# A change to a kernel

A Trainium2 kernel in raw Bass. Each change is traced through the code before it is run; then its result is given, and at the end why.

## The kernel

This version passes the check below. Parts that the changes do not touch are left out, as marked.

~~~python
from contextlib import ExitStack
import concourse.bass as bass
from concourse import mybir
F32 = mybir.dt.float32
F32R = mybir.dt.float32r
BF16 = mybir.dt.bfloat16
I32 = mybir.dt.int32
ALU = mybir.AluOpType
ACT = mybir.ActivationFunctionType
AX_X = mybir.AxisListType.X
P = 128
NEG = -1e30
LN_EPS = 1e-5
CLIP_EPS = 1e-5
QMAX = 127.0
ROUND = 12582912.0
XB_SLOT = 24
EXP_SLOT = 8
GELU_SLOT = 22
CENTRE_SLOT = (23, 23, 25, 27)
NORM_SLOT = (24, 26, 28, 30)
ROUND_SLOT = (25, 27, 29, 31)
TURN_SLOT = (28, 30, 32, 34)
TAKE_SLOT = (29, 31, 33, 35)
FFN0_SLOT = (30, 32, 34, 36)
END = 39
FIRST_SLOTS = (*((n,) for n in range(33)), (33, 34), (35, 36), (37, 38))
FFN_AT = (5, 7, 8)
LOW_DVE = (0, 1, 2, 6, 8, 14, 15, 21, 22, 31, 32, 34, 37)
LAG = 6
LAST_LAG = 3
RING = 6
EXPERTS_BEFORE = 3
HIGH_PRE = {3: (0, 1, 2, 3, 4, 5), 8: (6,), 22: (7, 8)}
LOW_PE = {3: (0,), 9: (1, 2, 3, 4, 5, 6), 19: (7, 8)}
LOW_TAKE = {7: (0,), 9: (1, 2, 3, 4), 21: (5, 6), 23: (7, 8)}
SPLIT_FIRST = {0: (3, 0), 1: (3, 1), 2: (3, 2), 3: (4, 0), 4: (4, 1), 5: (4, 2), 7: (5, 0), 9: (5, 1), 11: (5, 2),
               13: (6, 0), 15: (6, 1), 17: (6, 2), 19: (7, 0), 20: (7, 1), 21: (7, 2), 24: (8, 0), 26: (8, 1),
               28: (8, 2)}
def at_least(eng, sem, value):
    if isinstance(value, int) and value <= 0:
        return
    eng.wait_ge(sem, value)
def build(nc, x, itok, fside, sgate, c_w1, c_b1, c_v, ln1_g, ln1_b, w1, b1, ln2_g, ln2_b, w2, b2,
          Wg, Wu, Wd, Sg, Su, Sd, w_gate, w_up, w_down, out):
    B, S, D = x.shape
    A = c_w1.shape[1]
    H = w1.shape[0]
    E, _, F = Wg.shape
    H1 = w_gate.shape[0]
    NX = E + 1
    NB = 2
    TT = NB * S
    NBLK = TT // P
    LB = S // P
    NT = B * S // TT
    FC = F // P
    HC = H // P
    GC = H1 // P
    NE = NX * FC
    WC = 3 * F
    assert D == P and TT == 512 and F == 512 and H == 512
    EXPERTS = [("expert", c) for c in range(NE)]
    MIDDLE = list(EXPERTS)
    for c, at in enumerate(FFN_AT):
        MIDDLE.insert(at, ("ffn", c))
    FFN = [("ffn", c) for c in range(GC)]
    SEQ = [EXPERTS] + [MIDDLE] * (NT - 2) + [EXPERTS + FFN] + [FFN]
    BASE = [sum(len(q) for q in SEQ[:t]) for t in range(NT + 2)]
    CHUNKS = BASE[NT + 1]
    TILE_OF = [t for t in range(NT + 1) for _ in SEQ[t]]
    def group(g):
        t = TILE_OF[g]
        kind, c = SEQ[t][g - BASE[t]]
        return (t, c // FC) if kind == "expert" else (t - 1, "ffn")
    FIRST_OF, LAST_OF = {}, {}
    for g in range(CHUNKS):
        FIRST_OF.setdefault(group(g), g)
        LAST_OF[group(g)] = g
    BANK = {k: 1 if k == (NT - 2, "ffn") else 0 if k[1] == "ffn" else k[1] % 2 for k in FIRST_OF}
    TAKEN = {k: n + 1 for n, k in enumerate(sorted(LAST_OF, key=LAST_OF.get))}
    def bank_free(k):
        earlier = [q for q in FIRST_OF if BANK[q] == BANK[k] and FIRST_OF[q] < FIRST_OF[k]]
        return TAKEN[max(earlier, key=FIRST_OF.get)] if earlier else 0
    DUE = []
    for g in range(BASE[NT]):
        t = TILE_OF[g]
        p = g - BASE[t]
        due = p - (LAST_LAG if t == NT - 1 else LAG)
        if t < NT - 1 and p >= EXP_SLOT + 2:
            due = max(due, EXP_SLOT - 1)
        if t < NT - 1 and p >= GELU_SLOT + 1:
            due = max(due, GELU_SLOT - 1)
        DUE.append(BASE[t] + (-2 if p == 0 and t > 0 else max(due, -1)))
    low_dve_first = [p for p in LOW_DVE if p < NE - GC] + [p - GC for p in LOW_DVE if p >= NE]
    def by_dve(g):
        t = TILE_OF[g]
        return g - BASE[t] in (low_dve_first if t == 0 else LOW_DVE)
    masked = ((0, 0, P), (0, S, 2 * S), (1, 0, S), (1, S + P, 2 * S), (2, 0, P), (2, S + P, 2 * S))
    assert LB == 2
    x_tiles = x.rearrange("b (l p) d -> p (b l) d", p=P)
    out_tiles = out.rearrange("b (l p) d -> p (b l) d", p=P)
    with ExitStack() as ctx:
        def sb(name, shape, dt=F32):
            return ctx.enter_context(nc.sbuf_tensor(name, shape, dt))
        def psum(name, shape, dt=F32):
            return ctx.enter_context(nc.psum_tensor(name, shape, dt))
        def sem(name):
            return ctx.enter_context(nc.semaphore(name))
        gate_ps = psum("gate_ps", [P, 2, TT])
        up_ps = psum("up_ps", [P, 2, TT])
        down_ps = psum("down_ps", [P, 2, TT])
        bank_a = psum("bank_a", [P, 512])
        bank_b = psum("bank_b", [P, 512])
        wx_hi = sb("wx_hi", [P, NX, WC], F32R)
        wx_lo = sb("wx_lo", [P, NX, WC], F32R)
        wf_hi = sb("wf_hi", [P, 3, H1], F32R)
        wf_lo = sb("wf_lo", [P, 3, H1], F32R)
        stage = sb("stage", [P, 2, WC])
        w1q = sb("w1q", [P, H], BF16)
# ... lines 121 to 174 left out
        xT = hid[:, 0, :]
        tanhT = hid[0:A, 1, :]
        srow = hid[0:NB, 0, 0:S]
        mrow = srow
        cmax = hid[0:NB, 0, S:2 * S]
        pT = hid[:, 2:4, :].rearrange("p b (l j) -> p b l j", l=LB)
        stats2 = sb("stats2", [P, NBLK, 6])
        mv2 = sb("mv2", [P, NBLK, 2])
        v2 = sb("v2", [P, NBLK])
        a2 = sb("a2", [P, NBLK])
        am2 = sb("am2", [P, 3, NBLK])
        rs2 = sb("rs2", [P, NBLK])
        q2 = sb("q2", [P, NBLK, H], BF16)
        q1 = q2[:, 0, :].rearrange("p (j d) -> p j d", j=NBLK)
        q1T = q2[:, 1, :]
        q2T = sb("q2T", [P, NBLK, HC * P], BF16)
        xb = xin[:, :, 0:D]
        x1_all = sb("x1_all", [P, NT * NBLK, D])
        xT_hi = sb("xT_hi", [P, TT], F32R)
        xT_lo = sb("xT_lo", [P, TT], F32R)
        w12 = x1_all[:, NBLK:3 * NBLK, :].rearrange("p (n c) d -> p n (c d)", n=2)
        silu = sb("silu", [P, 3, TT])
        wf_raw = silu[:, :, 0:H1]
        prod = silu
        h_hi = sb("h_hi", [P, RING, TT], F32R)
        h_lo = sb("h_lo", [P, RING, TT], F32R)
        acc = sb("acc", [P, TT])
        neg_f32 = acc[0:NB, 0:NB * P].rearrange("p (b q) -> p b q", b=NB)
        y_hi = sb("y_hi", [P, TT], F32R)
        y_lo = sb("y_lo", [P, TT], F32R)
        small_in = sem("small_in")
        cw_in = sem("cw_in")
        ln1_in = sem("ln1_in")
        w12_in = sem("w12_in")
        wf_in = sem("wf_in")
        first_in = sem("first_in")
        raw_in = [[sem(f"raw_in{n}_{part}") for part in range(3)] for n in range(2)]
        const_ok = sem("const_ok")
        scal_ok = sem("scal_ok")
        wsum_ok = sem("wsum_ok")
        wmean_ok = sem("wmean_ok")
        wq_ok = sem("wq_ok")
        wqT_ok = sem("wqT_ok")
        wqT_read = sem("wqT_read")
# ... lines 219 to 281 left out
        gate_ok = sem("gate_ok")
        up_ok = sem("up_ok")
        silu_ok = sem("silu_ok")
        prod_ok = sem("prod_ok")
        hi_ok = sem("hi_ok")
        lo_dve_ok = sem("lo_dve_ok")
        lo_pool_ok = sem("lo_pool_ok")
# ... lines 289 to 292 left out
        stored = sem("stored")
        def low_done(g):
            mine = sum(by_dve(n) == by_dve(g) for n in range(g + 1))
            return (lo_dve_ok if by_dve(g) else lo_pool_ok), mine
        def slots_at(t, pos):
            return FIRST_SLOTS[pos] if t == 0 else (pos,)
        def low_bank(n):
            return (gate_ps[:, 0, :], gate_ps[:, 1, :], up_ps[:, 0, :])[n % 3]
        ffn1_ps = (up_ps[:, 1, 0:H1], down_ps[:, 0, 0:H1], down_ps[:, 1, 0:H1])
        block = ctx.enter_context(nc.Block())
        def expert_dma(eng, e, part):
            st = stage[:, e % 2, part * F:(part + 1) * F]
            src = ((Wg, Wu, Wd)[part][e] if e < E else (Sg, Su, Sd)[part])
            if part == 2:
                st, src = st.rearrange("p (c d) -> p c d", c=FC), src.rearrange("(c p) d -> p c d", p=P)
            eng.dma_start(st, src).then_inc(raw_in[e % 2][part], 16)
        def expert_split(eng, e, parts=3):
            eng.wait_ge(whi_ok, 3 * e + parts)
            eng.wait_ge(wlo_ok, 3 * e + parts)
        @block.sync
        def _(sp):
            def store_tile(t):
                sp.wait_ge(read_ok, TAKEN[t, "ffn"])
                rows = slice(t * NBLK, (t + 1) * NBLK)
                sp.dma_start(out_tiles[:, rows, :], x1_all[:, rows, :]).then_inc(stored, 16)
            def load_tile(t):
                sp.wait_ge(x1_ok, NBLK * t)
                sp.wait_ge(bar_ok, t)
                sp.dma_start(xin[:, :, 0:D], x_tiles[:, t * NBLK:(t + 1) * NBLK, :]).then_inc(x_in, 16)
                sp.dma_start(itok_r[:, :], itok[t * NB:(t + 1) * NB].rearrange("(b o) -> b o", o=1))\
                    .then_inc(itok_in, 16)
# ... lines 324 to 332 left out
            for n, wsrc in enumerate((w_gate, w_up)):
                sp.dma_start(wf_raw[:, n, :].bitcast(I32).rearrange("p (c d) -> p c d", c=GC),
                             wsrc.rearrange("(c p) d -> p c d", p=P)).then_inc(wf_in, 16)
            sp.dma_start(wf_raw[:, 2, :].bitcast(I32), w_down).then_inc(wf_in, 16)
            for dst, src in ((g1_bc, ln1_g), (be1_bc, ln1_b)):
                sp.dma_start(dst[:, :], src.partition_broadcast(P)).then_inc(ln1_in, 16)
# ... lines 339 to 356 left out
        def raw_count(e):
            return 16 * (e // 2 + 1)
        @block.gpsimd
        def _(pool):
# ... lines 361 to 394 left out
            def split_low(e, part):
                cols = slice(part * F, (part + 1) * F)
                pool.wait_ge(whi_ok, 3 * e + part + 1)
                pool.tensor_tensor(wx_lo[:, e, cols], stage[:, e % 2, cols], wx_hi[:, e, cols].bitcast(F32),
                                   ALU.subtract).then_inc(wlo_ok, 1)
            def layer0(slot, t):
                if slot == 1:
                    at_least(pool, itok_in, 16 * t + 16)
                    at_least(pool, mrow_ok, t)
                    pool.tensor_copy(kind_r[:, 2:3], itok_r[:, :]).then_inc(bar_step, 1)
                    at_least(pool, bar_step, 5 * t + 1)
                    pool.tensor_scalar(kind_r[:, 0:1], kind_r[:, 2:3], 0.0, None, ALU.is_equal)\
                        .then_inc(bar_step, 1)
                    pool.tensor_scalar(kind_r[:, 1:2], kind_r[:, 2:3], 1.0, None, ALU.is_equal)\
                        .then_inc(bar_step, 1)
                    at_least(pool, bar_step, 5 * t + 3)
                    pool.tensor_scalar(bar_r[:, 0:2], kind_r[:, 0:2], 1.0, -NEG, ALU.subtract, ALU.mult)\
                        .then_inc(bar_step, 1)
                    pool.tensor_tensor(kind_r[:, 3:4], kind_r[:, 0:1], kind_r[:, 1:2], ALU.add)\
                        .then_inc(bar_step, 1)
                    at_least(pool, bar_step, 5 * t + 5)
                    pool.tensor_scalar(bar_r[:, 2:3], kind_r[:, 3:4], NEG, None, ALU.mult).then_inc(bar_ok, 1)
                    at_least(pool, scal_ok, 6)
                    at_least(pool, diff_ok, NB * t)
                if slot in (2, 3, 4):
                    for n in (2 * slot - 4, 2 * slot - 3):
                        b, k = n // 3, n % 3
                        ins = pool.tensor_scalar(kind_id[:, b, k, :], ident_bf[:, :], kind_all[:, k, t * NB + b:t * NB + b + 1],
                                                 None, ALU.mult)
                    ins.then_inc(kind_ok, 1)
                if slot == 11:
                    pool.wait_ge(v1_step, 3 * t + 3)
                    at_least(pool, ln1_ok, t)
                    pool.tensor_tensor(v1[:, 3, :], v1[:, 2, :], half[:, :], ALU.pow).then_inc(rstd1_ok, 1)
                    pool.wait_ge(rstd1_ok, t + 1)
                    pool.tensor_tensor(a1[:, :], v1[:, 3, :], rden[:, :], ALU.mult).then_inc(a1_ok, 1)
                if slot == (14 if t == 0 else XB_SLOT):
                    at_least(pool, pool_ok, NB * t + NB)
                    pool.tensor_tensor(xb, xb, b2_bc[:, :].unsqueeze(1).to_broadcast([P, NBLK, D]), ALU.add)\
                        .then_inc(xb_ok, 1)
                if slot == 13:
                    at_least(pool, am1_step, 3 * t + 3)
                    at_least(pool, z_ok, NBLK * t)
                    at_least(pool, wmean_ok, 2)
                    pool.tensor_scalar(rs1[:, :], am1[:, 1, :], wdeq[:, 0:1], None, ALU.mult).then_inc(rs1_ok, 1)
                if slot == 22:
                    pool.wait_ge(v2_ok, t + 1)
                    at_least(pool, ln2_ok, NBLK * t)
                    pool.tensor_tensor(a2[:, :], v2[:, :], half[:, :], ALU.pow).then_inc(a2_ok, 1)
                if slot == 38:
                    at_least(pool, x1_ok, NBLK * t + NBLK)
                    pool.tensor_copy(x1_all[:, t * NBLK:(t + 1) * NBLK, :], x1[:, :, :]).then_inc(x1kept, 1)
            def low(g):
                pool.wait_ge(hi_ok, g + 1)
                pool.tensor_tensor(h_lo[:, g % RING, :], prod[:, g % 3, :], h_hi[:, g % RING, :].bitcast(F32),
                                   ALU.subtract).then_inc(lo_pool_ok, 1)
            def tile(t, ahead):
                for pos in range(len(SEQ[t])):
                    g = BASE[t] + pos
                    if g >= 1 and not by_dve(g - 1):
                        low(g - 1)
                    if ahead is not None:
                        for slot in slots_at(t, pos):
                            layer0(slot, ahead)
                    if t == 0 and pos in SPLIT_FIRST:
                        split_low(*SPLIT_FIRST[pos])
            for slot in range(END):
                if slot == 14:
                    pool.wait_ge(small_in, 16 * 6)
                layer0(slot, 0)
            for t in range(NT):
                tile(t, t + 1 if t + 1 < NT else None)
            for g in range(BASE[NT] - 1, CHUNKS):
                if not by_dve(g):
                    low(g)
        @block.scalar
        def _(act):
            def split_high(e, part):
                cols = slice(part * F, (part + 1) * F)
                act.wait_ge(raw_in[e % 2][part], raw_count(e))
                act.activation(wx_hi[:, e, cols], stage[:, e % 2, cols], ACT.Copy).then_inc(whi_ok, 1)
            def low_take(n):
                act.wait_ge(wlo_ps, n + 1)
                act.activation(wx_lo[:, n // 3, (n % 3) * F:(n % 3 + 1) * F], low_bank(n), ACT.Copy)\
                    .then_inc(wlo_ok, 1)
            def layer0(slot, t):
                if slot == 1:
                    act.wait_ge(xaT_ok, t + 1)
                    act.activation(xT[:, :], bank_a[:, :], ACT.Copy).then_inc(xT_ok, 1)
                if slot == 3:
                    act.wait_ge(attn_ok, t + 1)
                    act.activation(tanhT[:, :], bank_b[0:A, :], ACT.Tanh, bias=cb1[:, 0:1]).then_inc(tanh_ok, 1)
                if slot == 8:
                    act.wait_ge(scol_ok, t + 1)
                    for b in range(NB):
                        bank = (bank_a, bank_b)[b]
                        act.wait_ge(diff_ok, NB * t + b + 1)
                        for l in range(LB):
                            ins = act.activation(pT[:, b, l, :], bank[:, l * S:(l + 1) * S], ACT.Exp,
                                                 bias=scol[:, b * LB + l:b * LB + l + 1])
                        ins.then_inc(p_ok, 1)
                if slot == 14:
                    act.wait_ge(am1_step, 3 * t + 3)
                    for j in range(NBLK):
                        ins = act.activation(lnx[:, j, :], lnx[:, j, :], ACT.Identity, bias=magic[:, 0:1],
                                             scale=am1[:, 2, j:j + 1])
                    ins.then_inc(q1f_ok, 1)
                    act.wait_ge(q1f_ok, t + 1)
                    at_least(act, q2ps_ok, NBLK * t)
                    act.activation(q1[:, :, :], lnx[:, :, :], ACT.Identity, bias=magic[:, 1:2]).then_inc(q1_ok, 1)
                if slot == 16:
                    act.wait_ge(q1ps_ok, t + 1)
                    act.activation(q1T[:, :], bank_a[:, 0:TT // 2].bitcast(BF16), ACT.Copy).then_inc(q1T_ok, 1)
                if slot == GELU_SLOT:
                    for j in range(NBLK):
                        act.wait_ge(z_ok, NBLK * t + j + 1)
                        act.activation(hid[:, j, :], hid[:, j, :], ACT.Gelu).then_inc(gelu_ok, 1)
                for j in range(NBLK):
                    if slot == ROUND_SLOT[j]:
                        act.wait_ge(am2_step, 16 * t + 4 * j + 3)
                        act.activation(hid[:, j, :], hid[:, j, :], ACT.Identity, bias=magic[:, 0:1],
                                       scale=am2[:, 2, j:j + 1]).then_inc(q2f_ok, 1)
                        act.wait_ge(q2f_ok, NBLK * t + j + 1)
                        at_least(act, q2ps_ok, NBLK * (t - 1) + j + 1)
                        act.activation(q2[:, j, :], hid[:, j, :], ACT.Identity, bias=magic[:, 1:2])\
                            .then_inc(q2_ok, 1)
                    if slot == TAKE_SLOT[j]:
                        act.wait_ge(q2ps_ok, NBLK * t + j + 1)
                        act.activation(q2T[:, j, :], bank_b[:, 0:TT // 2].bitcast(BF16),
                                       ACT.Copy).then_inc(q2T_ok, 1)
                if slot == END:
                    act.wait_ge(x1T_ps, t + 1)
                    at_least(act, up_ok, BASE[t])
                    act.activation(xT_hi[:, :], bank_b[:, :], ACT.Copy).then_inc(xhi_ok, 1)
            def high(g):
                act.wait_ge(prod_ok, g + 1)
                at_least(act, down_ok, g - RING + 1)
                act.activation(h_hi[:, g % RING, :], prod[:, g % 3, :], ACT.Copy).then_inc(hi_ok, 1)
            def gate_silu(g):
                act.wait_ge(gate_ok, g + 1)
                if g >= 3:
                    act.wait_ge(*low_done(g - 3))
                act.activation(silu[:, g % 3, :], gate_ps[:, g % 2, :], ACT.Silu).then_inc(silu_ok, 1)
            def mixture_high(t):
                act.wait_ge(read_ok, TAKEN[t, NX - 1])
                act.wait_ge(up_ok, BASE[t + 1])
                act.activation(y_hi[:, :], acc[:, :], ACT.Copy).then_inc(yhi_ok, 1)
            def tile(t, ahead):
                for pos in range(len(SEQ[t])):
                    g = BASE[t] + pos
                    if pos >= 1:
                        high(g - 1)
                    if ahead is not None and pos == GELU_SLOT:
                        layer0(pos, ahead)
                    gate_silu(g)
                    if t > 0 and pos == 2:
                        mixture_high(t - 1)
                    if ahead is not None and pos != GELU_SLOT:
                        for slot in slots_at(t, pos):
                            layer0(slot, ahead)
                    if t == 0 and pos in SPLIT_FIRST:
                        split_high(*SPLIT_FIRST[pos])
                if ahead is not None:
                    layer0(END, ahead)
                high(BASE[t + 1] - 1)
            act.dma_start(cw1[:, :], c_w1).then_inc(cw_in, 16)
            act.dma_start(cb1[:, :], c_b1.rearrange("(a o) -> a o", o=1)).then_inc(first_in, 16)
            act.dma_start(vcol[:, :], c_v.rearrange("(a o) -> a o", o=1)).then_inc(first_in, 16)
            act.wait_ge(const_ok, 1)
            act.activation(warm[:, :], half[:, 0:1], ACT.Exp)
            act.wait_ge(const_ok, 9)
            act.activation(neg_sel[:, :, :], neg_f32, ACT.Copy).then_inc(neg_ok, 1)
            act.activation(neg_ident[:, :], ident[:, :], ACT.Copy, scale=-1.0).then_inc(neg_ok, 1)
            for slot in range(END + 1):
                if slot == 3:
                    act.wait_ge(first_in, 16 * 3)
                layer0(slot, 0)
                for n in LOW_TAKE.get(slot, ()):
                    low_take(n)
                for n in HIGH_PRE.get(slot, ()):
                    split_high(n // 3, n % 3)
                if slot == 22:
                    act.wait_ge(wfT_ok, 3)
                    for n in range(3):
                        ins = act.activation(wf_hi[:, n, :], ffn1_ps[n], ACT.Copy)
                    ins.then_inc(wfhi_ok, 1)
            for t in range(NT):
                tile(t, t + 1 if t + 1 < NT else None)
            mixture_high(NT - 1)
            for g in range(BASE[NT], CHUNKS):
                gate_silu(g)
                high(g)
        @block.vector
        def _(dve):
            def kinds():
                dve.wait_ge(first_in, 16 * 3)
                dve.tensor_copy(itok_f[:, :], itok_bc[:, :]).then_inc(scal_ok, 2)
                dve.wait_ge(scal_ok, 2)
                for k in range(2):
                    dve.tensor_scalar(kind_all[:, k, :], itok_f[:, :], float(k), None, ALU.is_equal)\
                        .then_inc(scal_ok, 1)
                dve.wait_ge(scal_ok, 4)
                dve.tensor_scalar(kind_all[:, 2, :], kind_all[:, 0, :], -1.0, 1.0, ALU.mult, ALU.add)\
                    .then_inc(scal_ok, 1)
                dve.wait_ge(scal_ok, 5)
                dve.tensor_tensor(kind_all[:, 2, :], kind_all[:, 2, :], kind_all[:, 1, :], ALU.subtract)\
                    .then_inc(scal_ok, 1)
            def counts():
                dve.wait_ge(const_ok, 21)
                dve.wait_ge(scal_ok, 6)
                dve.tensor_tensor(cnt_all[:, :, :], kind_all[:, 0, :].unsqueeze(2).to_broadcast([P, B, LB]),
                                  cnt_base[:, 0, :].unsqueeze(1).to_broadcast([P, B, LB]), ALU.mult)\
                    .then_inc(scal_ok, 1)
                for k in (1, 2):
                    dve.wait_ge(scal_ok, 5 + 2 * k)
                    dve.tensor_tensor(cnt_tmp[:, :, :], kind_all[:, k, :].unsqueeze(2).to_broadcast([P, B, LB]),
                                      cnt_base[:, k, :].unsqueeze(1).to_broadcast([P, B, LB]), ALU.mult)\
                        .then_inc(scal_ok, 1)
                    dve.wait_ge(scal_ok, 6 + 2 * k)
                    dve.tensor_tensor(cnt_all[:, :, :], cnt_all[:, :, :], cnt_tmp[:, :, :], ALU.add)\
                        .then_inc(scal_ok, 1)
            def mixture_scalars():
                dve.wait_ge(small_in, 16 * 6)
                dve.tensor_scalar(one_m_sg[:, :], sg_bc[:, :], -1.0, 1.0, ALU.mult, ALU.add).then_inc(scal_ok, 1)
                dve.tensor_copy(coef_all[:, :, E], sg_bc[:, :]).then_inc(scal_ok, 1)
                dve.wait_ge(scal_ok, 13)
                dve.tensor_tensor(coef_all[:, :, 0:E], fs_bc[:, :, :],
                                  one_m_sg[:, :].unsqueeze(2).to_broadcast([P, B, E]), ALU.mult)\
                    .then_inc(scal_ok, 1)
                dve.wait_ge(scal_ok, 14)
            def sum_weights():
                dve.wait_ge(w12_in, 32)
                for n in range(2):
                    ins = dve.tensor_reduce(absum[:, n:n + 1], w12[:, n, :], AX_X, ALU.add,
                                            apply_absolute_value=True)
                ins.then_inc(wsum_ok, 1)
            def quantise_weights():
                dve.wait_ge(wsum_ok, 2)
                dve.tensor_scalar(wdeq[:, :], down_ps[:, 1, 0:2], 1.0 / (H * D), CLIP_EPS, ALU.mult, ALU.max)\
                    .then_inc(wmean_ok, 1)
                dve.wait_ge(wmean_ok, 1)
# ... lines 636 to 638 left out
                for n in range(2):
                    dve.tensor_scalar(raw[:, n, :], raw[:, n, :], wscale[:, n:n + 1], 1.0, ALU.mult, ALU.min)\
                        .then_inc(wmean_ok, 1)
                for n in range(2):
                    dve.wait_ge(wmean_ok, 3 + n)
                    dve.tensor_scalar(raw[:, n, :], raw[:, n, :], -1.0, ROUND, ALU.max, ALU.add)\
                        .then_inc(wmean_ok, 1)
                for n in range(2):
                    dve.wait_ge(wmean_ok, 5 + n)
                    dve.tensor_scalar(q2[:, n, :], raw[:, n, :], ROUND, None, ALU.subtract).then_inc(wq_ok, 1)
            def transposed_quantised():
                dve.wait_ge(wqT_ok, 2)
                for n, dst in enumerate((w1q[:, :], w2q[:, :, :].rearrange("p c d -> p (c d)"))):
                    ins = dve.tensor_copy(dst, down_ps[:, 0, :].bitcast(BF16)[:, n * H:(n + 1) * H])
                ins.then_inc(wqT_read, 2)
            def dequantise_ffn1():
                dve.wait_ge(wf_in, 48)
                dve.tensor_scalar(wf_raw, wf_raw.bitcast(I32), 1.0 / 127.0, None, ALU.mult).then_inc(deq_ok, 1)
            def ffn1_low():
                dve.wait_ge(wfhi_ok, 1)
                for n in range(3):
                    ins = dve.tensor_tensor(wf_lo[:, n, :], ffn1_ps[n], wf_hi[:, n, :].bitcast(F32), ALU.subtract)
                ins.then_inc(wflo_ok, 1)
            def layer0(slot, t):
                if slot == 4:
                    dve.wait_ge(srow_ps, t + 1)
                    dve.tensor_copy(srow, bank_b[0:NB, 0:S]).then_inc(srow_ok, 1)
                    dve.wait_ge(srow_ok, t + 1)
                    dve.tensor_tensor_scan(pmax[:, 1:S + 1], srow, srow, NEG, ALU.max, ALU.max)
                    dve.tensor_tensor_scan(smax[:, 1:S + 1][:, ::-1], srow[:, ::-1], srow[:, ::-1], NEG,
                                           ALU.max, ALU.max).then_inc(scan_ok, 1)
                if slot == 5:
                    dve.wait_ge(scan_ok, t + 1)
                    dve.tensor_tensor(cmax, pmax[:, 0:S], smax[:, 2:S + 2], ALU.max).then_inc(max_step, 1)
                    dve.wait_ge(scol_ps, t + 1)
                    dve.tensor_copy(scol[:, :], bank_a[:, 0:NBLK]).then_inc(scol_ok, 1)
                    dve.wait_ge(bar_ok, t + 1)
                    dve.wait_ge(max_step, 3 * t + 1)
                    at_least(dve, diff_ok, NB * t)
                    dve.tensor_scalar(mrow, pmax[:, 1:S + 1], bar_r[:, 0:1], None, ALU.add)\
                        .then_inc(max_step, 1)
                if slot == 6:
                    dve.wait_ge(max_step, 3 * t + 2)
                    dve.scalar_tensor_tensor(out=mrow, in0=smax[:, 1:S + 1], scalar=bar_r[:, 1:2],
                                             in1=mrow, op0=ALU.add, op1=ALU.max).then_inc(max_step, 1)
                    dve.wait_ge(max_step, 3 * t + 3)
                    for dst in (mrow_hi[:, :], mrow):
                        ins = dve.scalar_tensor_tensor(out=dst, in0=cmax, scalar=bar_r[:, 2:3],
                                                       in1=mrow, op0=ALU.add, op1=ALU.max)
                    ins.then_inc(mrow_ok, 1)
                    dve.wait_ge(mrow_ok, t + 1)
# ... lines 690 to 693 left out
                if slot == 10:
                    dve.wait_ge(scal_ok, 11)
                    dve.wait_ge(pool_ok, NB * t + NB)
                    for b in range(NB):
                        ins = dve.tensor_tensor(
                            den[:, b * LB:(b + 1) * LB].unsqueeze(2),
                            (bank_a, bank_b)[b][:, 0:LB * (D + 1)].rearrange("p (j c) -> p j c", j=LB)[:, :, D:D + 1],
                            cnt_all[:, t * NB + b, :].unsqueeze(2), ALU.mult)
                    ins.then_inc(den_step, 1)
                    dve.wait_ge(den_step, 2 * t + 1)
# ... lines 704 to 707 left out
                if slot == 11:
# ... lines 709 to 713 left out
                    at_least(dve, rstd1_ok, t)
                    dve.tensor_tensor(v1[:, 0, :], mv[:, :, 1], rden[:, :], ALU.mult).then_inc(v1_step, 1)
                    dve.wait_ge(v1_step, 3 * t + 1)
                    dve.tensor_tensor(v1[:, 1, :], v1[:, 0, :], rden[:, :], ALU.mult).then_inc(v1_step, 1)
                    dve.wait_ge(v1_step, 3 * t + 2)
                    dve.tensor_scalar(v1[:, 2, :], v1[:, 1, :], LN_EPS, None, ALU.add).then_inc(v1_step, 1)
                    at_least(dve, x1kept, t)
                    at_least(dve, xhi_ok, t)
                    dve.wait_ge(ln1_in, 16 * 2)
                    for j in range(NBLK):
                        ins = dve.scalar_tensor_tensor(out=lnx[:, j, :], in0=pooled[j][:, 0:D], scalar=mv[:, j, 0:1],
                                                       in1=g1_bc[:, :], op0=ALU.subtract, op1=ALU.mult)
                    ins.then_inc(ln1_mid, 1)
                if slot == 12:
                    dve.wait_ge(a1_ok, t + 1)
                    dve.wait_ge(ln1_mid, t + 1)
                    for j in range(NBLK):
                        ins = dve.scalar_tensor_tensor(out=lnx[:, j, :], in0=lnx[:, j, :], scalar=a1[:, j:j + 1],
                                                       in1=be1_bc[:, :], op0=ALU.mult, op1=ALU.add)
                    ins.then_inc(ln1_ok, 1)
                if slot == 13:
                    dve.wait_ge(ln1_ok, t + 1)
                    at_least(dve, rs1_ok, t)
                    dve.tensor_reduce(am1[:, 0, :], lnx[:, :, :], AX_X, ALU.max, apply_absolute_value=True)\
                        .then_inc(am1_step, 1)
                    dve.wait_ge(am1_step, 3 * t + 1)
                    dve.tensor_scalar(am1[:, 1, :], am1[:, 0, :], CLIP_EPS, 1.0 / QMAX, ALU.max, ALU.mult)\
                        .then_inc(am1_step, 1)
                    dve.wait_ge(am1_step, 3 * t + 2)
                    dve.reciprocal(am1[:, 2, :], am1[:, 1, :]).then_inc(am1_step, 1)
                for j in range(NBLK):
                    if slot == (17, 18, 19, 20)[j]:
# ... lines 746 to 748 left out
                        dve.scalar_tensor_tensor(out=hid[:, j, :], in0=(bank_b, bank_a)[j % 2][:, :],
                                                 scalar=rs1[:, j:j + 1], in1=b1_bc[:, :], op0=ALU.mult,
                                                 op1=ALU.add).then_inc(z_ok, 1)
                for j in range(NBLK):
                    if slot == GELU_SLOT:
                        dve.wait_ge(gelu_ok, NBLK * t + j + 1)
                        ins = dve.bn_stats(stats2[:, j, :], hid[:, j, :])
                        if j == NBLK - 1:
                            ins.then_inc(bns2_ok, 1)
                if slot == GELU_SLOT:
                    at_least(dve, bns2_ok, t + 1)
                    for j in range(NBLK):
# ... lines 761 to 763 left out
                    at_least(dve, a2_ok, t)
                    dve.tensor_scalar(v2[:, :], mv2[:, :, 1], LN_EPS, None, ALU.add).then_inc(v2_ok, 1)
                for j in range(NBLK):
                    if slot == CENTRE_SLOT[j]:
                        dve.wait_ge(mv2_ok, t + 1)
                        dve.scalar_tensor_tensor(out=hid[:, j, :], in0=hid[:, j, :], scalar=mv2[:, j, 0:1],
                                                 in1=g2_bc[:, :], op0=ALU.subtract, op1=ALU.mult)\
                            .then_inc(centre_ok, 1)
                for j in range(NBLK):
                    if slot == NORM_SLOT[j]:
# ... lines 774 to 776 left out
                        dve.scalar_tensor_tensor(out=hid[:, j, :], in0=hid[:, j, :], scalar=a2[:, j:j + 1],
                                                 in1=be2_bc[:, :], op0=ALU.mult, op1=ALU.add).then_inc(ln2_ok, 1)
                        dve.wait_ge(ln2_ok, NBLK * t + j + 1)
                        dve.tensor_reduce(am2[:, 0, j:j + 1], hid[:, j, :], AX_X, ALU.max,
                                          apply_absolute_value=True).then_inc(am2_step, 1)
                        n = 16 * t + 4 * j
                        dve.wait_ge(am2_step, n + 1)
                        dve.tensor_scalar(am2[:, 1, j:j + 1], am2[:, 0, j:j + 1], CLIP_EPS, 1.0 / QMAX, ALU.max,
                                          ALU.mult).then_inc(am2_step, 1)
                        dve.wait_ge(am2_step, n + 2)
                        dve.reciprocal(am2[:, 2, j:j + 1], am2[:, 1, j:j + 1]).then_inc(am2_step, 1)
                        dve.tensor_scalar(rs2[:, j:j + 1], am2[:, 1, j:j + 1], wdeq[:, 1:2], None, ALU.mult)\
                            .then_inc(am2_step, 1)
                if slot == 37:
                    dve.wait_ge(ffn0_ok, NBLK * t + NBLK)
                    dve.wait_ge(am2_step, 16 * t + 16)
                    dve.wait_ge(xb_ok, t + 1)
                    for j in range(NBLK):
                        dve.scalar_tensor_tensor(out=x1[:, j, :], in0=bank_a[:, j * D:(j + 1) * D],
                                                 scalar=rs2[:, j:j + 1], in1=xb[:, j, :], op0=ALU.mult,
                                                 op1=ALU.add).then_inc(x1_ok, 1)
                if slot == END:
                    dve.wait_ge(xhi_ok, t + 1)
                    dve.tensor_tensor(xT_lo[:, :], bank_b[:, :], xT_hi[:, :].bitcast(F32), ALU.subtract)\
                        .then_inc(xlo_ok, 1)
            def low(g):
                dve.wait_ge(hi_ok, g + 1)
                dve.tensor_tensor(h_lo[:, g % RING, :], prod[:, g % 3, :], h_hi[:, g % RING, :].bitcast(F32),
                                  ALU.subtract).then_inc(lo_dve_ok, 1)
            def multiply(g):
                dve.wait_ge(silu_ok, g + 1)
                dve.wait_ge(up_ok, g + 1)
                dve.tensor_tensor(prod[:, g % 3, :], silu[:, g % 3, :], up_ps[:, g % 2, :], ALU.mult)\
                    .then_inc(prod_ok, 1)
            def mix(t, e):
                dve.wait_ge(down_ok, LAST_OF[t, e] + 1)
                if e == 0:
                    at_least(dve, yhi_ok, t)
                    at_least(dve, ylo_ok, t)
                at_least(dve, read_ok, TAKEN[t, e] - 1)
                for b in range(NB):
                    cols = slice(b * S, (b + 1) * S)
                    scalar = coef_all[:, t * NB + b, e:e + 1]
                    if e == 0:
                        ins = dve.tensor_scalar(acc[:, cols], down_ps[:, e % 2, cols], scalar, None, ALU.mult)
                    else:
                        ins = dve.scalar_tensor_tensor(out=acc[:, cols], in0=down_ps[:, e % 2, cols], scalar=scalar,
                                                       in1=acc[:, cols], op0=ALU.mult, op1=ALU.add)
                ins.then_inc(read_ok, 1)
            def mixture_low(t):
                dve.wait_ge(yhi_ok, t + 1)
                dve.tensor_tensor(y_lo[:, :], acc[:, :], y_hi[:, :].bitcast(F32), ALU.subtract).then_inc(ylo_ok, 1)
            def output(t):
                dve.wait_ge(down_ok, LAST_OF[t, "ffn"] + 1)
                dve.wait_ge(x1kept, t + 1)
                rows = x1_all[:, t * NBLK:(t + 1) * NBLK, :]
                dve.tensor_tensor(rows, down_ps[:, BANK[t, "ffn"], :].rearrange("p (j d) -> p j d", j=NBLK), rows,
                                  ALU.add).then_inc(read_ok, 1)
            def take(first, last):
                for k in sorted(TAKEN, key=TAKEN.get):
                    if first < LAST_OF[k] <= last:
                        (output(k[0]) if k[1] == "ffn" else mix(*k))
            def tile(t, ahead):
                for pos in range(len(SEQ[t])):
                    g = BASE[t] + pos
                    if g >= 2:
                        take(DUE[g - 2], DUE[g - 1])
                    if g >= 1 and by_dve(g - 1):
                        low(g - 1)
                    if ahead is not None and pos == GELU_SLOT:
                        layer0(pos, ahead)
                    multiply(g)
                    if t > 0 and pos == 3:
                        mixture_low(t - 1)
                    if ahead is not None and pos != GELU_SLOT:
                        for slot in slots_at(t, pos):
                            layer0(slot, ahead)
                if ahead is not None:
                    layer0(END, ahead)
            for slot in range(END + 1):
                if slot == 0:
                    kinds()
                    sum_weights()
                layer0(slot, 0)
                if slot == 6:
                    quantise_weights()
                    counts()
                if slot == 13:
                    transposed_quantised()
                    dequantise_ffn1()
                    mixture_scalars()
                if slot == NORM_SLOT[-1]:
                    ffn1_low()
            for t in range(NT):
                tile(t, t + 1 if t + 1 < NT else None)
            mix(NT - 1, NX - 1)
            mixture_low(NT - 1)
            output(NT - 2)
            for g in range(BASE[NT], CHUNKS):
                multiply(g)
                if by_dve(g):
                    low(g)
            output(NT - 1)
        @block.tensor
        def _(pe):
            def mean_weights():
                pe.wait_ge(wsum_ok, 1)
                pe.matmul(down_ps[:, 1, 0:2], ones[:, :], absum[:, :], start=True, stop=True).then_inc(wsum_ok, 1)
            def transpose_ffn0():
                pe.wait_ge(wq_ok, 2)
                for n in range(2):
                    bank = down_ps[:, 0, :].bitcast(BF16)[:, n * H:(n + 1) * H]
                    for c in range(HC):
                        ins = pe.transpose(bank[:, c * P:(c + 1) * P], q2[:, n, c * P:(c + 1) * P], ident_bf[:, :])
                    ins.then_inc(wqT_ok, 1)
            def transpose_ffn1():
                pe.wait_ge(deq_ok, 1)
                for n in range(3):
                    for c in range(GC):
                        ins = pe.transpose(ffn1_ps[n][:, c * P:(c + 1) * P], wf_raw[:, n, c * P:(c + 1) * P],
                                           ident[:, :])
                    ins.then_inc(wfT_ok, 1)
            def split_low(n):
                e, cols = n // 3, slice((n % 3) * F, (n % 3 + 1) * F)
                pe.wait_ge(raw_in[e % 2][n % 3], raw_count(e))
                at_least(pe, wlo_ok, n - 2)
                pe.matmul(low_bank(n), ident[:, :], stage[:, e % 2, cols], start=True, stop=False)
                pe.wait_ge(whi_ok, n + 1)
                pe.matmul(low_bank(n), neg_ident[:, :], wx_hi[:, e, cols], start=False, stop=True)\
                    .then_inc(wlo_ps, 1)
            def layer0(slot, t):
                if slot == 0:
                    pe.wait_ge(x_in, 16 * t + 16)
# ... lines 910 to 951 left out
                if slot == 16:
                    pe.wait_ge(q1_ok, t + 1)
                    for j in range(NBLK):
                        ins = pe.transpose(bank_a[:, 0:TT // 2].bitcast(BF16)[:, j * P:(j + 1) * P], q1[:, j, :],
                                           ident_bf[:, :])
                    ins.then_inc(q1ps_ok, 1)
# ... lines 958 to 987 left out
            def three(dst, w_hi, w_lo, m_hi, m_lo, first, last, shared=False):
                pe.matmul(dst, w_hi, m_hi, start=first, stop=False, skip_group_check=shared)
                pe.matmul(dst, w_hi, m_lo, start=False, stop=False, skip_group_check=shared)
                return pe.matmul(dst, w_lo, m_hi, start=False, stop=last, skip_group_check=shared)
            def gate_up(g):
# ... lines 993 to 1010 left out
                if kind == "expert" and c == 0:
                    pe.matmul(gate_ps[:, g % 2, :], w[0][0], m[0], start=True, stop=False)
                    pe.matmul(gate_ps[:, g % 2, :], w[0][1], m[0], start=False, stop=False)
                    pe.wait_ge(xlo_ok, t + 1)
                    pe.matmul(gate_ps[:, g % 2, :], w[0][0], m[1], start=False, stop=True).then_inc(gate_ok, 1)
                else:
                    three(gate_ps[:, g % 2, :], *w[0], *m, True, True).then_inc(gate_ok, 1)
                at_least(pe, prod_ok, g - 1)
                three(up_ps[:, g % 2, :], *w[1], *m, True, True).then_inc(up_ok, 1)
            def down(g):
                t = TILE_OF[g]
                kind, c = SEQ[t][g - BASE[t]]
                k = group(g)
                n = g % RING
                pe.wait_ge(hi_ok, g + 1)
                pe.wait_ge(*low_done(g))
                if g == FIRST_OF[k]:
                    at_least(pe, read_ok, bank_free(k))
# ... lines 1029 to 1041 left out
            def downs(first, last):
                for g in range(first, last + 1):
                    down(g)
            def tile(t, ahead):
                for pos in range(len(SEQ[t])):
                    g = BASE[t] + pos
                    since = DUE[g - 1] if g else -1
                    if t > 0 and pos == 0:
                        downs(since + 1, g - 3)
                        since = g - 3
                    gate_up(g)
                    downs(since + 1, DUE[g])
                    if ahead is not None:
                        for slot in slots_at(t, pos):
                            layer0(slot, ahead)
# ... lines 1057 to 1082 left out
_INS = ["x", "itok_B_0_2", "fside_Bx8_0", "condB_sharedgateprob", "L0_cond_W1", "L0_cond_b1", "L0_cond_v",
# ... lines 1084 to 1086 left out
def kernel(**inputs):
# ... lines 1088 to 1092 left out
    for name in _INS:
        a = np.ascontiguousarray(inputs[name])
        arrays[f"in_{name}"] = a
        args.append(nc.dram_tensor(f"in_{name}", a.shape, mybir.dt.from_np(a.dtype), kind="ExternalInput").ap())
    out = nc.dram_tensor("out_0", arrays["in_x"].shape, F32, kind="ExternalOutput").ap()
# ... lines 1098 to 1101 left out
~~~

## The check

Each version is built for the chip and then run in the instruction-level simulator with its race detector on. The run must end, and the outputs must be finite and agree with the reference within bounds. A version can fail by a data race, a semaphore race, a deadlock, NaN or inf, wrong values, a read of memory that it has not written, or a refusal by the build. The simulator fills memory that was never written with NaN and refuses most reads of bytes that still belong to an earlier tile. The race detector takes semaphore waits and drains, with what follows from them, as order. Queue order serves between TensorE's matmuls and transposes, except in the row-tile case below; on another engine it does not order a compute instruction's write after an earlier compute instruction's read, whatever the distance. It also counts as data races, when nothing orders them, two engines on one PSUM bank and 32-partition quadrant, reads included; two matmuls from different row tiles of one tiling mode into one bank and quadrant; and two Pool instructions in which different Q7 cores both read or both write the same 16 partitions, the cores being counted from each operand's start partition. A wait on an engine's compute instruction covers its earlier compute instructions. Most reads of SBUF or PSUM bytes last written under another tensor's name are refused, padding included.

## Change 1, to the kernel above

~~~diff
--- before.py
+++ after.py
@@ -27,9 +27,10 @@
 FIRST_SLOTS = (*((n,) for n in range(33)), (33, 34), (35, 36), (37, 38))
 FFN_AT = (5, 7, 8)
 LOW_DVE = (0, 1, 2, 6, 8, 14, 15, 21, 22, 31, 32, 34, 37)
-LAG = 6
+LAGS = {0: 2, 1: 3, 3: 4, 5: 5, 7: 6, 10: 3, 13: 4, 16: 5, 19: 6, 24: 3, 28: 4, 33: 5}
 LAST_LAG = 3
 RING = 6
+PRODS = 4
 EXPERTS_BEFORE = 3
 HIGH_PRE = {3: (0, 1, 2, 3, 4, 5), 8: (6,), 22: (7, 8)}
 LOW_PE = {3: (0,), 9: (1, 2, 3, 4, 5, 6), 19: (7, 8)}
@@ -86,12 +87,8 @@
     for g in range(BASE[NT]):
         t = TILE_OF[g]
         p = g - BASE[t]
-        due = p - (LAST_LAG if t == NT - 1 else LAG)
-        if t < NT - 1 and p >= EXP_SLOT + 2:
-            due = max(due, EXP_SLOT - 1)
-        if t < NT - 1 and p >= GELU_SLOT + 1:
-            due = max(due, GELU_SLOT - 1)
-        DUE.append(BASE[t] + (-2 if p == 0 and t > 0 else max(due, -1)))
+        lag = LAST_LAG if t == NT - 1 and p else LAGS[max(n for n in LAGS if n <= p)]
+        DUE.append(max(g - lag, DUE[-1] if DUE else -1))
     low_dve_first = [p for p in LOW_DVE if p < NE - GC] + [p - GC for p in LOW_DVE if p >= NE]
     def by_dve(g):
         t = TILE_OF[g]
@@ -193,8 +190,8 @@
         xT_hi = sb("xT_hi", [P, TT], F32R)
         xT_lo = sb("xT_lo", [P, TT], F32R)
         w12 = x1_all[:, NBLK:3 * NBLK, :].rearrange("p (n c) d -> p n (c d)", n=2)
-        silu = sb("silu", [P, 3, TT])
-        wf_raw = silu[:, :, 0:H1]
+        silu = sb("silu", [P, PRODS, TT])
+        wf_raw = silu[:, 0:3, 0:H1]
         prod = silu
         h_hi = sb("h_hi", [P, RING, TT], F32R)
         h_lo = sb("h_lo", [P, RING, TT], F32R)
@@ -446,7 +443,7 @@
                     pool.tensor_copy(x1_all[:, t * NBLK:(t + 1) * NBLK, :], x1[:, :, :]).then_inc(x1kept, 1)
             def low(g):
                 pool.wait_ge(hi_ok, g + 1)
-                pool.tensor_tensor(h_lo[:, g % RING, :], prod[:, g % 3, :], h_hi[:, g % RING, :].bitcast(F32),
+                pool.tensor_tensor(h_lo[:, g % RING, :], prod[:, g % PRODS, :], h_hi[:, g % RING, :].bitcast(F32),
                                    ALU.subtract).then_inc(lo_pool_ok, 1)
             def tile(t, ahead):
                 for pos in range(len(SEQ[t])):
@@ -529,12 +526,12 @@
             def high(g):
                 act.wait_ge(prod_ok, g + 1)
                 at_least(act, down_ok, g - RING + 1)
-                act.activation(h_hi[:, g % RING, :], prod[:, g % 3, :], ACT.Copy).then_inc(hi_ok, 1)
+                act.activation(h_hi[:, g % RING, :], prod[:, g % PRODS, :], ACT.Copy).then_inc(hi_ok, 1)
             def gate_silu(g):
                 act.wait_ge(gate_ok, g + 1)
-                if g >= 3:
-                    act.wait_ge(*low_done(g - 3))
-                act.activation(silu[:, g % 3, :], gate_ps[:, g % 2, :], ACT.Silu).then_inc(silu_ok, 1)
+                if g >= PRODS:
+                    act.wait_ge(*low_done(g - PRODS))
+                act.activation(silu[:, g % PRODS, :], gate_ps[:, g % 2, :], ACT.Silu).then_inc(silu_ok, 1)
             def mixture_high(t):
                 act.wait_ge(read_ok, TAKEN[t, NX - 1])
                 act.wait_ge(up_ok, BASE[t + 1])
@@ -542,21 +539,18 @@
             def tile(t, ahead):
                 for pos in range(len(SEQ[t])):
                     g = BASE[t] + pos
-                    if pos >= 1:
+                    gate_silu(g)
+                    if g >= 1:
                         high(g - 1)
-                    if ahead is not None and pos == GELU_SLOT:
-                        layer0(pos, ahead)
-                    gate_silu(g)
                     if t > 0 and pos == 2:
                         mixture_high(t - 1)
-                    if ahead is not None and pos != GELU_SLOT:
+                    if ahead is not None:
                         for slot in slots_at(t, pos):
                             layer0(slot, ahead)
                     if t == 0 and pos in SPLIT_FIRST:
                         split_high(*SPLIT_FIRST[pos])
                 if ahead is not None:
                     layer0(END, ahead)
-                high(BASE[t + 1] - 1)
             act.dma_start(cw1[:, :], c_w1).then_inc(cw_in, 16)
             act.dma_start(cb1[:, :], c_b1.rearrange("(a o) -> a o", o=1)).then_inc(first_in, 16)
             act.dma_start(vcol[:, :], c_v.rearrange("(a o) -> a o", o=1)).then_inc(first_in, 16)
@@ -580,6 +574,7 @@
                     ins.then_inc(wfhi_ok, 1)
             for t in range(NT):
                 tile(t, t + 1 if t + 1 < NT else None)
+            high(BASE[NT] - 1)
             mixture_high(NT - 1)
             for g in range(BASE[NT], CHUNKS):
                 gate_silu(g)
@@ -801,12 +796,12 @@
                         .then_inc(xlo_ok, 1)
             def low(g):
                 dve.wait_ge(hi_ok, g + 1)
-                dve.tensor_tensor(h_lo[:, g % RING, :], prod[:, g % 3, :], h_hi[:, g % RING, :].bitcast(F32),
+                dve.tensor_tensor(h_lo[:, g % RING, :], prod[:, g % PRODS, :], h_hi[:, g % RING, :].bitcast(F32),
                                   ALU.subtract).then_inc(lo_dve_ok, 1)
             def multiply(g):
                 dve.wait_ge(silu_ok, g + 1)
                 dve.wait_ge(up_ok, g + 1)
-                dve.tensor_tensor(prod[:, g % 3, :], silu[:, g % 3, :], up_ps[:, g % 2, :], ALU.mult)\
+                dve.tensor_tensor(prod[:, g % PRODS, :], silu[:, g % PRODS, :], up_ps[:, g % 2, :], ALU.mult)\
                     .then_inc(prod_ok, 1)
             def mix(t, e):
                 dve.wait_ge(down_ok, LAST_OF[t, e] + 1)
@@ -841,14 +836,12 @@
                     g = BASE[t] + pos
                     if g >= 2:
                         take(DUE[g - 2], DUE[g - 1])
+                    multiply(g)
                     if g >= 1 and by_dve(g - 1):
                         low(g - 1)
-                    if ahead is not None and pos == GELU_SLOT:
-                        layer0(pos, ahead)
-                    multiply(g)
                     if t > 0 and pos == 3:
                         mixture_low(t - 1)
-                    if ahead is not None and pos != GELU_SLOT:
+                    if ahead is not None:
                         for slot in slots_at(t, pos):
                             layer0(slot, ahead)
                 if ahead is not None:
~~~

### Trace

1. Hunks in order.
 - Constants: `LAG` becomes table `LAGS`; `PRODS = 4` is new.
 - `DUE`: the order of PE `down` calls and DVE takes (`down_ok`, `read_ok`, `down_ps` banks).
 - `silu`/`prod`: 3 to 4 slots, +2048 B per partition; `wf_raw` becomes `silu[:, 0:3, 0:H1]`.
 - Pool `low`, ACT `high`, `gate_silu`: index `% PRODS`; the wait becomes `low_done(g - PRODS)`.
 - ACT `tile`: `gate_silu(g)` before `high(g-1)`; a tile's last `high` moves into the next tile's position 0; the GELU layer0 moves after both.
 - ACT tail: `high(BASE[NT] - 1)` added.
 - DVE `low`, `multiply`: index; `multiply(g)` before `low(g-1)`; GELU layer0 after both.

2. Shapes. `FFN_AT` has three entries, so GC = 3; LOW_DVE, the slot table and XB_SLOT fit E = 8, giving NX = 9, NE = 36. Tile 0 has 36 positions, later ones 39. MIDDLE puts e0 at 0-3, e1 at 4,6,9,10, ffn at 5,7,8, e2 at 11-14, up to e8 at 35-38.

3. `DUE`, positions relative to a middle tile: p=0: -2; 1: -2; 2: -1; 3: -1; 4: 0; 5: 0; 6: 1; 7: 1; 8: 2; 9: 3; 10: 7; 11: 8; 12: 9; 13: 9; 14: 10; 15: 11; 16: 11; 19: 13; 21: 15; 23: 17; 24: 21; 27: 24; 28: 24; 32: 28; 33: 28; 38: 33. It never falls, so no chunk is issued twice or skipped. At the next p=0, `downs(since + 1, g - 3)` issues 34, 35, 36, then 37 after `gate_up`. In tile 0, `DUE[0..3]` = -1 and `DUE[35]` = 30, and tile 1 continues with 31-33, then 34.

4. Could a reused slot of `prod` be overwritten under a reader? Slot g%4 last held g-4. `gate_silu(g)` waits `low_done(g-4)`; that `low` waited `hi_ok`, so `high(g-4)` has also read it. `multiply(g)` waits `silu_ok, g+1` and writes in place. `low_done` counts increments of one engine's own queue, with the same `by_dve` as the issuers. For g=4 it is `low(0)`, DVE count 1. Closed by `act.wait_ge(*low_done(g - PRODS))`.

5. Slot 3 is first written by `gate_silu(3)` before any read. Slots 0-2 held `wf_raw`; ACT passed `wfT_ok, 3` at slot 22 before the first `gate_silu`, so those PE reads are complete. `wf_raw` keeps shape [P,3,384], which the DMA, dequantise and transposes use.

6. Does `gate_silu(g)` ahead of `high(g-1)` deadlock? It needs `gate_ok` for g and `low(g-4)`. `low(g-4)` is issued at position g-3 on DVE or Pool and needs `high(g-4)`, also at ACT position g-3. DVE `low(g-1)` follows `multiply(g)`, which needs `gate_silu(g)`, already before `high(g-1)` on ACT. No cycle. PE's up matmul at g needs `prod_ok, g-1`, that is `multiply(g-2)`. The gate bank's wait is in a left-out part of gate_up.

7. `h_hi` ring: `high(g-1)` waits `down_ok, g-6`, so down(g-7) must be issued without help from it. The largest lag is 6, so `DUE[g-1] >= g-7`: at p=10, down 3 is issued at p=9; at the tile's next p=0, chunk 32 is below `DUE` = 33. `h_lo` follows through `hi_ok`. Closed by `at_least(act, down_ok, g - RING + 1)`.

8. Can PE `down` want a `low` that comes later? The smallest lag is 2, only at p=0: down(g-2) needs `low(g-2)`, issued at position g-1. Before `gate_up` at p=0 the latest is g-3, from position g-2. down(BASE-1) comes at p=2, and its `high` is now at p=0 and its `low` at p=0 on Pool or DVE. Closed.

9. Bank waits at the jumps. At p=10 PE issues 4,5,6,7; 5 opens ffn on bank 0 and waits for e0's take. `DUE[9]` = 3, so DVE takes e0 at position 10 before `multiply(10)`, needing only work through position 9. Closed. At p=24 (18-21), 19 opens e4 and waits for e2, last 14, due at 20, taken at 21. e2 at 15 needs ffn (taken at 12); e3 at 21 needs e1 (taken at 15); e5 at 26 needs e3 (taken at 25); e8 needs e6, last 30, taken at 36. In tile 0, e2's first down at p=11 needs e0, taken at 10; at p=24, e5's first chunk 20 needs e3, taken at 22.

10. Tile boundary, the tightest place: e8 and the next e0 share bank 0. down(BASE-1) is at p=2; DVE takes e8 at position 3; down(BASE) is at p=4, or p=3 in the last tile, after `gate_up(3)`. ACT's `mixture_high(t-1)` at position 2 waits for this take, one position later than formerly. Does DVE reach position 3? `multiply(2)` needs `gate_silu(2)` and `low(1)` needs `high(1)`, both before `mixture_high` on ACT. The printed DVE slot 2 has nothing. The take precedes `multiply(3)`, which would need ACT position 3. Then `mixture_low` at position 3 follows. No cycle.

11. `acc`: the next `mix` with e=0 comes at position 10 and waits `yhi_ok`, `ylo_ok`. PE reads y for ffn at position 5, after `mixture_low`. `y_hi` rewrite waits `up_ok, BASE[t+1]`, covering earlier readers.

12. GELU at position 22: ACT waits `z_ok` from DVE slots 17-20; DVE waits `gelu_ok` after `multiply(22)` and `low(21)`, whose producers `gate_silu(22)` and `high(21)` precede GELU on ACT. Pool's `v2_ok` wait follows its own `low(21)`. No circular wait. END: ACT waits `x1T_ps` before `high(BASE-1)`; its producer's printed dependencies do not use that `high`.

13. Tail: lag 3 leaves `DUE[BASE[NT]-1]` at 35 relative, as before, and the last DVE take reaches 34. So e8 (35) and ffn NT-2 (38) are taken by the explicit `mix` and `output`, once each. The moved `high(BASE[NT] - 1)` precedes `mixture_high(NT - 1)`, hence `down` and `low` for 38 can finish. Every chunk gets one `high`: positions g>=1 in tiles, this one, and the tail loop.

14. Operands keep their dtypes and start partition 0. The growth is 2048 B; allocations are left out and B is not printed, so the total cannot be formed. The remaining doubt is space and a left-out use of `LAG` or of three slots.

15. Weighing: no fault was met. The riskiest new access is ACT's write of `silu[:, g % PRODS, :]`, closed by `low_done(g - PRODS)`; the riskiest order is the e8 take at position 3 against `mixture_high` at position 2, closed by `gate_silu` and `high` standing before it. The version is expected to pass.

Verdict before the run: it passes the check (chance of passing: 84 in 100).

### Result

The version passed the check. It also gave the right result on a Trainium2 chip.

## Why change 1 passed

A near version failed with a data race:

~~~text
RaceCondition: Single-core race (core 0)
WRITE(silu) without proper synchronization with prior op READ(silu) which is DVE instruction #109, but this WRITE is only synchronized with DVE instructions through #108.
Prior Instruction I-2030 : DVE TensorTensor wait:S[hi_ok]>=1 out=[dt.float32r@h_lo_set:[[3072, 128], [1, 512]]] in=[dt.float32@silu_set:[[2048, 128], [1, 512]], dt.float32@h_hi_set:[[3072, 128], [1, 512]]] op=AluOpType.subtract  update:S[lo_dve_ok]++1
Current Instruction I-698 : ACT Activation wait:S[gate_ok]>=4 out=[dt.float32@silu_set:[[2048, 128], [1, 512]]] in=[dt.float32@gate_ps_set+512:[[1024, 128], [1, 512]], 0, 1, 0] func=ActivationFunctionType.Silu  update:S[silu_ok]++1
~~~

From that version to this one:

~~~diff
--- before.py
+++ after.py
@@ -444,5 +444,5 @@
             def low(g):
                 pool.wait_ge(hi_ok, g + 1)
-                pool.tensor_tensor(h_lo[:, g % RING, :], prod[:, g % 3, :], h_hi[:, g % RING, :].bitcast(F32),
+                pool.tensor_tensor(h_lo[:, g % RING, :], prod[:, g % PRODS, :], h_hi[:, g % RING, :].bitcast(F32),
                                    ALU.subtract).then_inc(lo_pool_ok, 1)
             def tile(t, ahead):
@@ -527,10 +527,10 @@
                 act.wait_ge(prod_ok, g + 1)
                 at_least(act, down_ok, g - RING + 1)
-                act.activation(h_hi[:, g % RING, :], prod[:, g % 3, :], ACT.Copy).then_inc(hi_ok, 1)
+                act.activation(h_hi[:, g % RING, :], prod[:, g % PRODS, :], ACT.Copy).then_inc(hi_ok, 1)
             def gate_silu(g):
                 act.wait_ge(gate_ok, g + 1)
                 if g >= PRODS:
                     act.wait_ge(*low_done(g - PRODS))
-                act.activation(silu[:, g % 3, :], gate_ps[:, g % 2, :], ACT.Silu).then_inc(silu_ok, 1)
+                act.activation(silu[:, g % PRODS, :], gate_ps[:, g % 2, :], ACT.Silu).then_inc(silu_ok, 1)
             def mixture_high(t):
                 act.wait_ge(read_ok, TAKEN[t, NX - 1])
@@ -797,10 +797,10 @@
             def low(g):
                 dve.wait_ge(hi_ok, g + 1)
-                dve.tensor_tensor(h_lo[:, g % RING, :], prod[:, g % 3, :], h_hi[:, g % RING, :].bitcast(F32),
+                dve.tensor_tensor(h_lo[:, g % RING, :], prod[:, g % PRODS, :], h_hi[:, g % RING, :].bitcast(F32),
                                   ALU.subtract).then_inc(lo_dve_ok, 1)
             def multiply(g):
                 dve.wait_ge(silu_ok, g + 1)
                 dve.wait_ge(up_ok, g + 1)
-                dve.tensor_tensor(prod[:, g % 3, :], silu[:, g % 3, :], up_ps[:, g % 2, :], ALU.mult)\
+                dve.tensor_tensor(prod[:, g % PRODS, :], silu[:, g % PRODS, :], up_ps[:, g % 2, :], ALU.mult)\
                     .then_inc(prod_ok, 1)
             def mix(t, e):
~~~

The most fragile place is slot reuse in `silu`, which `prod` aliases. `gate_silu(g)` now runs before `high(g-1)` and waits only for the `low` of four chunks back. That is sufficient because every reader and writer indexes `g % PRODS` with PRODS = 4. Slot g % 4 last held chunk g-4, and `act.wait_ge(*low_done(g - PRODS))` covers its last reader. That `low` had itself waited for `hi_ok`, so `high(g-4)` had read the slot too.

The near version kept this wait but indexed with `g % 3`. Its message names an ACT Silu write waiting only `gate_ok`>=4, which is `gate_silu(3)`. No low wait applies there, since 3 < PRODS, yet 3 % 3 = 0 is the slot that DVE's `low(0)` (`hi_ok`>=1) reads. The write was ordered with DVE only through #108, while the read is #109. With `g % PRODS`, chunk 3 takes slot 3 and chunk 4 waits for `low(0)`. Pool's `low(3)` against `gate_silu(6)` would likely race in the same way (not run).

The deciding rule comes from the code and the message: the distance waited for must not exceed the number of slots. The new order makes no cycle in the printed lines: besides `gate_ok` for g, `gate_silu(g)` needs only `low(g-4)`, whose `high` and `low` are issued at position g-3.

The trace in hindsight. Step 4 decided it, with steps 6 to 10 closing the order and the banks; their recounted numbers hold.

Step 11 is false without its limit: "The next `mix` with e=0 comes at position 10". In the last tile LAST_LAG = 3 gives relative DUE 3 at position 6, so that mix comes at position 7, still after `mixture_low` at position 3.

Step 12 is false: "Pool's `v2_ok` wait follows its own `low(21)`". 21 is in `LOW_DVE`, so DVE runs it; Pool's latest there is `low(20)`.

The gate bank (step 6), the y reads (step 11) and the producer of `x1T_ps` (step 12) rested on left-out lines. The pass settles these, and the space doubt of step 14, for this version.

To carry over. When a shared buffer gains a slot and a writer's wait is moved back by one chunk, check that every index into it, on each engine, uses the new count, and test the last chunk that skips the wait.
